# A change to a kernel

A Trainium2 kernel in raw Bass. Each change is traced through the code before it is run; then its result is given, and at the end why.

## The inputs

From the reference program:

~~~python
kernel_name = 'mk_metaformer_d1_conv_nchw384_r4_fc019b'
~~~

The reference program's inputs, by name, type and shape:

~~~text
x: float32 [1, 96, 48, 48]
L0_conv_w_qkv: float32 [288, 96]
L0_conv_b_qkv: float32 [288]
L0_conv_w_dw: float32 [288, 1, 3, 3]
L0_conv_b_dw: float32 [288]
L0_conv_w_proj: float32 [96, 96]
L0_conv_b_proj: float32 [96]
L0_conv_temperature: float32 [8, 1, 1]
L0_conv_a1: float32 [1]
L0_conv_a2: float32 [1]
L0_conv_a3: float32 [1]
L0_conv_a4: float32 [1]
L0_ffn_gate_w: float32 [96, 4]
L0_ffn_gate_b: float32 [4]
L0_ffn_w1: float32 [4, 96, 384]
L0_ffn_b1: float32 [4, 384]
L0_ffn_w2: float32 [4, 384, 96]
L0_ffn_b2: float32 [4, 96]
~~~

## The kernel

This version passes the check below. Parts that the changes do not touch are left out, as marked.

~~~python
import concourse.bass as bass
from concourse import mybir
from contextlib import ExitStack
F32 = mybir.dt.float32
F32R = mybir.dt.float32r
BF16 = mybir.dt.bfloat16
I32 = mybir.dt.int32
ALU = mybir.AluOpType
ACT = mybir.ActivationFunctionType
AX = mybir.AxisListType
C = 96
IMG = 48
TOK = IMG * IMG
POOL = IMG // 2
PIX = POOL * POOL
PAD = POOL + 2
HEADS = 8
DH = C // HEADS
KEEP = (DH // 2, DH * 2 // 3, DH * 3 // 4, DH * 4 // 5)
E = 4
HID = 4 * C
HT = HID // 128
NH = E * HT
CH = 384
NCH = TOK // CH
TPC = CH // 128
NT = TOK // 128
# ... lines 28 to 33 stand in the diff
HP = PIX // 2
P_QKV = 0
P_PROJ = P_QKV + 3 * C
P_GATE = P_PROJ + C
P_DW = P_GATE + E
P_BDW = P_DW + 27
P_BPROJ = P_BDW + 3
P_TEMP = P_BPROJ + 1
P_A = P_TEMP + 1
# ... lines 43 to 57 stand in the diff
            return ctx.enter_context(nc.sbuf_tensor(name, shape, dt))
        def sem(name):
            return ctx.enter_context(nc.semaphore(name))
        psum = ctx.enter_context(nc.psum_tensor("psum", [128, 8 * BANK], F32))
        def bank(b, rows=C, cols=BANK, at=0):
            return psum[0:rows, b * BANK + at:b * BANK + at + cols]
        xs = sb("xs", [C, TOK])
# ... lines 65 to 82 stand in the diff
        var = sb("var", [128, NT])
# ... lines 84 to 91 stand in the diff
        vc = sb("vc", [C, PIX])
        diag = sb("diag", [C, 9 * C])
        sqj = sb("sqj", [C, PIX])
        ssq = sb("ssq", [C, 2])
        n2 = sb("n2", [C, 2])
        n2h = sb("n2h", [C, 2])
        n2t = sb("n2t", [C, 2])
# ... lines 99 to 106 left out
        equal = sb("equal", [C, DH * DH])
        rank = sb("rank", [C, DH])
        kept = sb("kept", [C, 4 * DH])
        ksum = sb("ksum", [C, 4])
        coef = sb("coef", [C, 4])
        att = sb("att", [C, DH])
        att_blk = sb("att_blk", [C, C])
# ... lines 114 to 124 stand in the diff
        gateT = sb("gateT", [128, TOK], BF16)
        gb = sb("gb", [C, 2 * CH])
        hf = sb("hf", [128, 2 * 2 * CH])
# ... lines 128 to 137 stand in the diff
        w_split = sem("w_split")
        dve_chain = sem("dve_chain")
# ... lines 140 to 149 stand in the diff
        nmax_done, exp_done = sem("nmax_done"), sem("exp_done")
        att_ready, attT_done, attT_copied = sem("att_ready"), sem("attT_done"), sem("attT_copied")
# ... lines 152 to 159 stand in the diff
        out_done = sem("out_done")
        block = ctx.enter_context(nc.Block())
        def padded(g):
            return pooled[:, g * PAD * PAD:(g + 1) * PAD * PAD].rearrange("p (a b) -> p a b", b=PAD)
        def tap(g, t, r0=0, rows=POOL):
            dy, dx = divmod(t, 3)
            return padded(g)[:, r0 + dy:r0 + dy + rows, dx:dx + POOL]
        def grid(ap):
            return ap.rearrange("p (a b) -> p a b", b=POOL)
        def cols(ap, c, n=CH):
# ... lines 170 to 179 stand in the diff
                sp.wait_ge(acc_done, c * E + E)
                sp.dma_start(out[:, bass.ds(c * CH, CH)], cols(xs, c)).then_inc(out_done, 16)
            sp.wait_ge(out_done, 16 * NCH)
        @block.gpsimd
        def _(pool):
            chain = [0]
            def link(ins):
# ... lines 187 to 249 stand in the diff
                act.wait_ge(av_done, b + 1)
                act.activation(go[:, b * HP:(b + 1) * HP], bank(6 + b, cols=HP), ACT.Gelu).then_inc(gelu_o, 1)
            for b in range(2):
# ... lines 253 to 267 stand in the diff
                        act.activation(cols(gb, e % 2), bank(6 + e % 2, cols=CH), ACT.Copy).then_inc(gb_copied, 1)
            def chunk(c, first=False):
                for p in range(NPAIR):
                    act.wait_ge(l1_done, c * NPAIR + p + 1)
                    if not (first and p < 2):
                        act.wait_ge(h_split, 2 * (c * NPAIR + p - 1))
                    act.activation(cols(hf, p % 2, 2 * CH).rearrange("p (j n) -> p j n", n=CH),
# ... lines 275 to 282 stand in the diff
                                           psum[0:3 * E, (6 + b % 2) * BANK:(6 + b % 2) * BANK + 384].bitcast(BF16),
                                           ACT.Copy).then_inc(gT_copied, 1)
                    if p >= LAG:
                        gates(c, p - LAG)
                    elif not first:
                        gates(c - 1, p - LAG + NPAIR)
            chunk(0, True)
            with act.Fori(1, NCH) as c:
                chunk(c)
            for q in range(NPAIR - LAG, NPAIR):
                gates(NCH - 1, q)
        @block.vector
        def _(dve):
            chain = [0]
            def link(ins):
                chain[0] += 1
                ins.then_inc(dve_chain, 1)
                dve.wait_ge(dve_chain, chain[0])
            def rsqrt(y, v, nh, t):
                link(dve.tensor_scalar(y.bitcast(I32), v.bitcast(I32), -0.5, 1597463007.0, ALU.mult, ALU.add))
                link(dve.tensor_scalar(nh, v, -0.5, None, ALU.mult))
                for _ in range(3):
# ... lines 305 to 331 stand in the diff
                        "p (a y b x) -> p a b y x", y=2, b=POOL, x=2)
# ... lines 333 to 350 stand in the diff
            dve.tensor_tensor(rqt[:, :], rnorm[:, 0:1], pars[0:C, P_TEMP:P_TEMP + 1], ALU.mult).then_inc(rnorm_done, 1)
            dve.wait_ge(rnorm_done, 1)
            dve.wait_ge(rk_spread, 1)
            link(dve.tensor_tensor(rk_blk[:, :], bank(1, cols=C), cst[0:C, K_BLK:K_BLK + C], ALU.mult))
            dve.wait_ge(score_done, 1)
            link(dve.scalar_tensor_tensor(sc_blk[:, :], bank(0, cols=C), rqt[:, 0:1], rk_blk[:, :], ALU.mult, ALU.mult))
            link(dve.tensor_reduce(sc[:, :], sc_blk[:, :].rearrange("p (h d) -> p d h", d=DH), AX.X, ALU.add))
            dve.tensor_reduce(nmax[:, :], sc[:, :], AX.X, ALU.max, negate=True).then_inc(nmax_done, 1)
            other = sc[:, :].unsqueeze(1).broadcast_to([C, DH, DH])
            own = sc[:, :].unsqueeze(2).broadcast_to([C, DH, DH])
            sq3 = lambda t: t[:, :].rearrange("p (i j) -> p i j", j=DH)
            dve.tensor_tensor(sq3(above), other, own, ALU.is_gt)
            link(dve.tensor_tensor(sq3(equal), other, own, ALU.is_equal))
            link(dve.tensor_tensor(equal[:, :], equal[:, :], cst[0:C, K_TRI:K_TRI + DH * DH], ALU.mult))
            link(dve.tensor_tensor(above[:, :], above[:, :], equal[:, :], ALU.add))
            link(dve.tensor_reduce(rank[:, :], sq3(above), AX.X, ALU.add))
            dve.wait_ge(exp_done, 1)
            for i, k in enumerate(KEEP):
                ins = dve.scalar_tensor_tensor(kept[:, i * DH:(i + 1) * DH], rank[:, :], float(k), ex[:, :],
                                               ALU.is_lt, ALU.mult, accum_out=ksum[:, i:i + 1])
            link(ins)
            link(dve.reciprocal(coef[:, :], ksum[:, :]))
            link(dve.tensor_tensor(coef[:, :], coef[:, :], pars[0:C, P_A:P_A + 4], ALU.mult))
            link(dve.tensor_scalar(att[:, :], kept[:, 0:DH], coef[:, 0:1], None, ALU.mult))
            for i in range(1, 4):
                link(dve.scalar_tensor_tensor(att[:, :], kept[:, i * DH:(i + 1) * DH], coef[:, i:i + 1], att[:, :],
                                              ALU.mult, ALU.add))
            dve.tensor_tensor(att_blk[:, :].rearrange("p (h d) -> p h d", d=DH),
                              att[:, :].unsqueeze(1).broadcast_to([C, HEADS, DH]),
                              cst[0:C, K_BLK:K_BLK + C].rearrange("p (h d) -> p h d", d=DH),
# ... lines 381 to 399 stand in the diff
                link(dve.reciprocal(gm[:, :], gm[:, :]))
                link(dve.tensor_tensor(g3(gs), g3(ge), per_e(gm), ALU.mult))
# ... lines 402 to 413 stand in the diff
                link(dve.tensor_scalar(gm[:, :], gm[:, :], 1e-9, None, ALU.add))
                link(dve.reciprocal(gm[:, :], gm[:, :]))
                link(dve.tensor_tensor(g3(gate), g3(gate), per_e(gm), ALU.mult))
                part = gparts[:, :].rearrange("p (t k e) -> p t k e", k=3, e=E)
                link(dve.tensor_copy(part[:, :, 0], g3(gate)))
                link(dve.tensor_tensor(g3(gs), g3(gate), part[:, :, 0], ALU.subtract))
                link(dve.tensor_copy(part[:, :, 1], g3(gs)))
                dve.tensor_tensor(part[:, :, 2], g3(gs), part[:, :, 1], ALU.subtract).then_inc(gparts_done, 1)
            def outputs(c, q):
                for e in range(E):
                    if last_pair(e) == q:
# ... lines 425 to 428 left out
                        dve.scalar_tensor_tensor(cols(yg, e % 2), bank(4 + e % 2, cols=CH),
                                                 pars[0:C, P_B2 + e:P_B2 + e + 1], cols(gb, e % 2),
                                                 ALU.add, ALU.mult).then_inc(y_gated, 1)
            def chunk(c, first=False):
                for p in range(NPAIR):
                    n = c * NPAIR + p
                    dve.wait_ge(gelu_done, n + 1)
                    if not (first and p < HB):
                        dve.wait_ge(l2_done, 2 * (n - HB + 1))
                    h = cols(hf, p % 2, 2 * CH)
                    hi, lo = cols(h_hi, p % HB, 2 * CH), cols(h_lo, p % HB, 2 * CH)
# ... lines 440 to 446 stand in the diff
                    elif not first:
                        outputs(c - 1, p - LAG + NPAIR)
            chunk(0, True)
            with dve.Fori(1, NCH) as c:
                chunk(c)
            for q in range(NPAIR - LAG, NPAIR):
# ... lines 453 to 502 stand in the diff
                    if n >= 4:
                        pe.wait_ge(pool_done, n - 3)
# ... lines 505 to 525 stand in the diff
                                start=(j == 0), stop=(j == TB - 1))
            ins.then_inc(score_done, 1)
            pe.wait_ge(rnorm_done, 1)
            pe.matmul(bank(1, cols=C), rnorm[:, 1:2].broadcast_to([C, C]), ident[0:C, 0:C],
                      start=True, stop=True).then_inc(rk_spread, 1)
# ... lines 531 to 537 stand in the diff
            for b in range(2):
# ... lines 539 to 552 stand in the diff
                    w = slice(j * 128, (j + 1) * 128)
                    pe.matmul(o, w1_hi[:, w], cols(xn_hi, c), start=True, stop=False)
                    pe.matmul(o, w1_hi[:, w], cols(xn_lo, c), start=False, stop=False)
                    ins = pe.matmul(o, w1_lo[:, w], cols(xn_hi, c), start=False, stop=True)
# ... lines 557 to 563 stand in the diff
                                  start=True, stop=True).then_inc(gb_done, 1)
                pe.wait_ge(h_split, 2 * (c * NPAIR + q + 1))
                for j in (2 * q, 2 * q + 1):
                    e, t = divmod(j, HT)
                    if t == 0 and not (isinstance(c, int) and c == 0 and e < 2):
                        pe.wait_ge(y_gated, c * E + e - 1)
                    o = bank(4 + e % 2, cols=CH)
                    w = slice(j * C, (j + 1) * C)
                    at = (q % HB) * 2 * CH + (j % 2) * CH
                    pe.matmul(o, w2_hi[:, w], h_hi[:, at:at + CH], start=(t == 0), stop=False)
                    pe.matmul(o, w2_hi[:, w], h_lo[:, at:at + CH], start=False, stop=False)
                    ins = pe.matmul(o, w2_lo[:, w], h_hi[:, at:at + CH], start=False, stop=(t == HT - 1))
                    ins.then_inc(l2_done, 1)
            def chunk(c, first=False):
                for p in range(NPAIR):
# ... lines 579 to 585 stand in the diff
                                pe.wait_ge(gT_copied, 1)
                            dst = psum[0:3 * E, (6 + b % 2) * BANK:(6 + b % 2) * BANK + 384].bitcast(BF16)
                            for t in range(6):
                                k = b * 6 + t
# ... lines 590 to 602 stand in the diff
                chunk(c)
            for q in range(NPAIR - LAG, NPAIR):
                second_product(NCH - 1, q)
def _constants():
# ... lines 607 to 617 stand in the diff
           L0_ffn_gate_w, L0_ffn_gate_b, L0_ffn_w1, L0_ffn_b1, L0_ffn_w2, L0_ffn_b2):
    import numpy as np
    import concourse.bacc as bacc
    from concourse import mybir as mb
    from concourse.bass_utils import run_bass_kernel_spmd as run
    f = lambda a: np.ascontiguousarray(np.asarray(a))
    par = np.zeros((C + 1, P_END), np.float32)
    par[:C, P_QKV:P_QKV + 3 * C] = f(L0_conv_w_qkv).T
    par[C, P_QKV:P_QKV + 3 * C] = f(L0_conv_b_qkv)
    par[:C, P_PROJ:P_PROJ + C] = f(L0_conv_w_proj).T
    par[:C, P_GATE:P_GATE + E] = f(L0_ffn_gate_w)
    par[C, P_GATE:P_GATE + E] = f(L0_ffn_gate_b)
    par[:C, P_DW:P_DW + 27] = f(L0_conv_w_dw).reshape(3, C, 9).transpose(1, 0, 2).reshape(C, 27)
    par[:C, P_BDW:P_BDW + 3] = f(L0_conv_b_dw).reshape(3, C).T
    par[:C, P_BPROJ] = f(L0_conv_b_proj)
    par[:C, P_TEMP] = np.repeat(f(L0_conv_temperature).reshape(-1), DH)
    for i, a in enumerate((L0_conv_a1, L0_conv_a2, L0_conv_a3, L0_conv_a4)):
        par[:C, P_A + i] = f(a)[0]
# ... lines 636 to 646 stand in the diff
    out = nc.dram_tensor("out", (C, TOK), mb.dt.float32, kind="ExternalOutput").ap()
    build(nc, *args, out)
    r = run(nc, [arrays], core_ids=[0])
    return r.results[0]["out"].reshape(1, C, IMG, IMG)
~~~

## The check

Each version is built for the chip and then run in the instruction-level simulator with its race detector on. The run must end, and the outputs must be finite and agree with the reference within bounds. A version can fail by a data race, a semaphore race, a deadlock, NaN or inf, wrong values, a read of memory that it has not written, or a refusal by the build. The simulator fills memory that was never written with NaN and refuses most reads of bytes that still belong to an earlier tile. The race detector takes semaphore waits and drains, with what follows from them, as order. Queue order serves between TensorE's matmuls and transposes, except in the row-tile case below; on another engine it does not order a compute instruction's write after an earlier compute instruction's read, whatever the distance. It also counts as data races, when nothing orders them, two engines on one PSUM bank and 32-partition quadrant, reads included; two matmuls from different row tiles of one tiling mode into one bank and quadrant; and two Pool instructions in which different Q7 cores both read or both write the same 16 partitions, the cores being counted from each operand's start partition. A wait on an engine's compute instruction covers its earlier compute instructions. Most reads of SBUF or PSUM bytes last written under another tensor's name are refused, padding included.

## Change 1, to the kernel above

~~~diff
--- before.py
+++ after.py
@@ -28,6 +28,7 @@
 HALF = NCH // 2
 NPAIR = NH // 2
 LAG = 2
+GATE_STEP = 2
 HB = 3
 BANK = 512
 TB = PIX // C
@@ -43,15 +44,13 @@
 P_B2 = P_A + 4
 P_END = P_B2 + E
 K_ID = 0
-K_CEN = K_ID + 128
-K_BLK = K_CEN + C
+K_BLK = K_ID + 128
 K_TRI = K_BLK + C
 K_TRIE = K_TRI + DH * DH
-K_SEL = K_TRIE + E * E
-K_END = K_SEL + E * C
+K_END = K_TRIE + E * E
 def last_pair(e):
     return (HT * e + HT - 1) // 2
-def build(nc, x, par, b1, w1, w2, const, out):
+def build(nc, x, xt, par, b1, w1, w2, const, sel, out):
     ctx = ExitStack()
     with ctx:
         def sb(name, shape, dt=F32):
@@ -65,18 +64,20 @@
         pars = sb("pars", [C + 1, P_END])
         cst = sb("cst", [128, K_END])
         ident = cst[:, K_ID:K_ID + 128]
-        ident_r = sb("ident_r", [128, 128], F32R)
         ident_b = sb("ident_b", [128, 128], BF16)
         sel_b = sb("sel_b", [128, E * C], BF16)
-        mean_w = sb("mean_w", [C, 1])
+        sels = sb("sels", [3 * E, E * C])
+        gate_r = sb("gate_r", [C + 1, 2 * E], F32R)
         w1s = sb("w1s", [C + 1, E * HID])
         w1_hi = sb("w1_hi", [C + 1, E * HID], F32R)
         w1_lo = sb("w1_lo", [C + 1, E * HID], F32R)
         w2s = sb("w2s", [128, NH * C])
         w2_hi = sb("w2_hi", [128, NH * C], F32R)
         w2_lo = sb("w2_lo", [128, NH * C], F32R)
-        xc = sb("xc", [C, TOK])
-        sq = sb("sq", [C, TOK])
+        xT = sb("xT", [128, NT * C])
+        xnT = sb("xnT", [128, NT * C])
+        stats = sb("stats", [128, NT * 6])
+        mv = sb("mv", [128, NT * 2])
         xn = sb("xn", [C + 1, TOK])
         xn_hi = sb("xn_hi", [C + 1, TOK], F32R)
         xn_lo = sb("xn_lo", [C + 1, TOK], F32R)
@@ -84,8 +85,6 @@
         seed = sb("seed", [128, NT])
         nhalf = sb("nhalf", [128, NT])
         newton = sb("newton", [128, NT])
-        rs_hi = sb("rs_hi", [128, NT], F32R)
-        rs_lo = sb("rs_lo", [128, NT], F32R)
         pooled = sb("pooled", [C, 3 * PAD * PAD])
         qkc = sb("qkc", [C, 2 * PIX])
         qkT = sb("qkT", [C, 2 * PIX])
@@ -114,11 +113,12 @@
         attT = sb("attT", [C, C])
         go = sb("go", [C, PIX])
         pr = sb("pr", [C, PIX])
+        g8 = sb("g8", [128, NT * 2 * E])
+        vprod = sb("vprod", [C, 2 * PIX])
         gs = sb("gs", [128, NT * E])
         gm = sb("gm", [128, NT])
         ge = sb("ge", [128, NT * E])
         gcmp = sb("gcmp", [128, NT * E * E])
-        geq = sb("geq", [128, NT * E * E])
         grank = sb("grank", [128, NT * E])
         gate = sb("gate", [128, NT * E])
         gparts = sb("gparts", [128, NT * 3 * E], BF16)
@@ -128,10 +128,13 @@
         h_hi = sb("h_hi", [128, HB * 2 * CH], F32R)
         h_lo = sb("h_lo", [128, HB * 2 * CH], F32R)
         yg = sb("yg", [C, 2 * CH])
-        x_in = [sem(f"x_in{i}") for i in range(3)]
+        x_in = sem("x_in")
+        xt_in = [sem(f"xt_in{i}") for i in range(2)]
+        sel_in = sem("sel_in")
         par_in, cst_in, w1_in, w2_in = sem("par_in"), sem("cst_in"), sem("w1_in"), sem("w2_in")
         ones_set = sem("ones_set")
         rows_set = sem("rows_set")
+        lastrow_set = sem("lastrow_set")
         ident_set = sem("ident_set")
         diag_set = sem("diag_set")
         sel_set = sem("sel_set")
@@ -140,10 +143,13 @@
         act_chain = sem("act_chain")
         pool_chain = sem("pool_chain")
         ln = [{n: sem(f"ln{i}_{n}") for n in
-               ("centred", "xc", "sq", "var", "rstd", "spread", "xn")} for i in range(2)]
+               ("stats", "normed", "turned", "xn")} for i in range(2)]
+        x2T_done = sem("x2T_done")
+        gate_split = sem("gate_split")
         qkv_done, pool_done = sem("qkv_done"), sem("pool_done")
-        conv_done = sem("conv_done")
-        vconv_done, v_ready = sem("vconv_done"), sem("v_ready")
+        kconv_done, k_ready = sem("kconv_done"), sem("k_ready")
+        qtap_done, qconv_done = sem("qtap_done"), sem("qconv_done")
+        vprod_done, v_ready = sem("vprod_done"), sem("v_ready")
         ssq_done, rnorm_done = sem("ssq_done"), sem("rnorm_done")
         qkT_done, qkT_copied = sem("qkT_done"), sem("qkT_copied")
         rk_spread, score_done = sem("rk_spread"), sem("score_done")
@@ -152,8 +158,8 @@
         av_done, gelu_o, proj_done, proj_ready = sem("av_done"), sem("gelu_o"), sem("proj_done"), sem("proj_ready")
         x2_ready = sem("x2_ready")
         split_hi, split_lo = sem("split_hi"), sem("split_lo")
-        gscore_done, gsub_done, gexp_done, gparts_done = (
-            sem("gscore_done"), sem("gsub_done"), sem("gexp_done"), sem("gparts_done"))
+        gscore_done, gscore_copied, gsub_done, gexp_done, gparts_done = (
+            sem("gscore_done"), sem("gscore_copied"), sem("gsub_done"), sem("gexp_done"), sem("gparts_done"))
         gT_done, gT_copied = sem("gT_done"), sem("gT_copied")
         l1_done, gelu_done, h_split, l2_done = sem("l1_done"), sem("gelu_done"), sem("h_split"), sem("l2_done")
         gb_done, gb_copied, y_gated, acc_done = sem("gb_done"), sem("gb_copied"), sem("y_gated"), sem("acc_done")
@@ -170,10 +176,12 @@
             return ap[:, bass.ds(c * n, n)]
         @block.sync
         def _(sp):
-            third = TOK // 3
-            sp.dma_start(xs[:, 0:third], x[:, 0:third]).then_inc(x_in[0], 16)
+            hw = NT // 2 * C
+            sp.dma_start(xT[:, 0:hw], xt[:, 0:hw]).then_inc(xt_in[0], 16)
             sp.dma_start(pars[:, :], par).then_inc(par_in, 16)
-            sp.dma_start(xs[:, 2 * third:], x[:, 2 * third:]).then_inc(x_in[2], 16)
+            sp.dma_start(w1s[0:C, :].rearrange("p (e h) -> p e h", e=E),
+                         w1.rearrange("e d h -> d e h")).then_inc(w1_in, 16)
+            sp.dma_start(w1s[C:C + 1, :], b1).then_inc(w1_in, 16)
             sp.dma_start(w2s[:, :].rearrange("p (j d) -> p j d", d=C),
                          w2.rearrange("e (t p) d -> p (e t) d", p=128)).then_inc(w2_in, 16)
             with sp.Fori(0, NCH) as c:
@@ -187,63 +195,89 @@
                 chain[0] += 1
                 ins.then_inc(pool_chain, 1)
                 pool.wait_ge(pool_chain, chain[0])
-            pool.memset(mean_w[:, :], 1.0 / C).then_inc(ones_set, 1)
             pool.memset(pooled[:, :], 0.0).then_inc(ones_set, 1)
             pool.memset(gateT[:, :].bitcast(F32), 0.0).then_inc(ones_set, 1)
             pool.wait_ge(par_in, 16)
             pool.wait_ge(cst_in, 16)
             for t in range(9):
                 pool.tensor_scalar(diag[:, t * C:(t + 1) * C], ident[0:C, 0:C],
-                                   pars[0:C, P_DW + 18 + t:P_DW + 19 + t], None, ALU.mult).then_inc(diag_set, 1)
-            pool.tensor_copy(sel_b[:, :], cst[:, K_SEL:K_SEL + E * C]).then_inc(sel_set, 1)
+                                   pars[0:C, P_DW + 9 + t:P_DW + 10 + t], None, ALU.mult).then_inc(diag_set, 1)
+            pool.memset(sel_b[:, :].bitcast(F32), 0.0).then_inc(sel_set, 1)
+            pool.wait_ge(sel_set, 1)
+            pool.wait_ge(sel_in, 16)
+            pool.tensor_copy(sel_b[0:3 * E, :], sels[:, :]).then_inc(sel_set, 1)
+            pool.wait_ge(sel_set, 2)
+            pool.wait_ge(gate_split, 1)
+            pool.tensor_tensor(gate_r[:, E:2 * E], pars[:, P_GATE:P_GATE + E], gate_r[:, 0:E].bitcast(F32),
+                               ALU.subtract).then_inc(gate_split, 1)
+            pool.wait_ge(gate_split, 2)
+            pool.memset(xn_hi[C:C + 1, :].bitcast(F32), 1.0).then_inc(lastrow_set, 1)
+            pool.memset(xn_lo[C:C + 1, :].bitcast(F32), 0.0).then_inc(lastrow_set, 1)
+            pool.wait_ge(lastrow_set, 2)
+            for t in range(1, 9):
+                pool.wait_ge(vprod_done, t + 1)
+                if t >= 2:
+                    pool.wait_ge(v_ready, t - 1)
+                pool.tensor_tensor(vc[:, :], vc[:, :], vprod[:, (t % 2) * PIX:(t % 2 + 1) * PIX],
+                                   ALU.add).then_inc(v_ready, 1)
+            pool.wait_ge(v_ready, 8)
             pool.wait_ge(w_split, 2)
             pool.tensor_tensor(w1_lo[:, :], w1s[:, :], w1_hi[:, :].bitcast(F32), ALU.subtract).then_inc(w_split, 1)
             pool.tensor_tensor(w2_lo[:, :], w2s[:, :], w2_hi[:, :].bitcast(F32), ALU.subtract).then_inc(w_split, 1)
-            for c in range(NCH):
-                pool.wait_ge(split_hi, c + 1)
-                pool.tensor_tensor(cols(xn_lo, c)[0:C], cols(xn, c)[0:C], cols(xn_hi, c)[0:C].bitcast(F32),
-                                   ALU.subtract).then_inc(split_lo, 1)
+            pool.wait_ge(w_split, 4)
             for c in range(NCH):
                 for e in range(E):
                     pool.wait_ge(y_gated, c * E + e + 1)
                     if e:
                         pool.wait_ge(acc_done, c * E + e)
                     pool.tensor_tensor(cols(xs, c), cols(xs, c), cols(yg, e % 2), ALU.add).then_inc(acc_done, 1)
-        def ln_scalar(act, i, ready):
-            s = ln[i]
-            for c in range(NCH):
-                act.wait_ge(s["centred"], c + 1)
-                act.activation(cols(xc, c), bank(ready[c % 2], cols=CH), ACT.Copy).then_inc(s["xc"], 1)
-                act.activation(cols(sq, c), bank(ready[c % 2], cols=CH), ACT.Square).then_inc(s["sq"], 1)
         @block.scalar
         def _(act):
-            third = TOK // 3
+            hw = NT // 2 * C
             act.dma_start(cst[:, :], const).then_inc(cst_in, 16)
-            act.dma_start(xs[:, third:2 * third], x[:, third:2 * third]).then_inc(x_in[1], 16)
-            act.dma_start(w1s[0:C, :].rearrange("p (e h) -> p e h", e=E),
-                          w1.rearrange("e d h -> d e h")).then_inc(w1_in, 16)
-            act.dma_start(w1s[C:C + 1, :], b1).then_inc(w1_in, 16)
+            act.dma_start(xT[:, hw:], xt[:, hw:]).then_inc(xt_in[1], 16)
+            act.dma_start(sels[:, :], sel).then_inc(sel_in, 16)
+            act.dma_start(xs[:, :], x).then_inc(x_in, 16)
             act.wait_ge(cst_in, 16)
-            act.activation(ident_r[:, :], ident, ACT.Copy).then_inc(ident_set, 1)
             act.activation(ident_b[:, :], ident, ACT.Copy).then_inc(ident_set, 1)
-            ln_scalar(act, 0, (0, 1))
-            act.wait_ge(w1_in, 32)
-            act.activation(w1_hi[:, :], w1s[:, :], ACT.Copy).then_inc(w_split, 1)
-            act.wait_ge(w2_in, 16)
-            act.activation(w2_hi[:, :], w2s[:, :], ACT.Copy).then_inc(w_split, 1)
-            for n, g in enumerate((1, 0)):
-                act.wait_ge(conv_done, n + 1)
-                act.activation(sqj[:, :], qkc[:, g * PIX:(g + 1) * PIX], ACT.Square,
-                               accum_out=ssq[:, g:g + 1]).then_inc(ssq_done, 1)
-                act.wait_ge(ssq_done, n + 1)
-                for b in range(2):
-                    act.wait_ge(qkT_done, 2 * n + b + 1)
-                    act.activation(qkT[:, g * PIX + b * HP:g * PIX + (b + 1) * HP],
-                                   bank(4 + 2 * g + b, cols=HP), ACT.Copy).then_inc(qkT_copied, 1)
-            for b in range(2):
-                act.wait_ge(vconv_done, b + 1)
-                act.activation(vc[:, b * HP:(b + 1) * HP], bank(2 + b, cols=HP), ACT.Identity,
-                               bias=pars[0:C, P_BDW + 2:P_BDW + 3]).then_inc(v_ready, 1)
+            act.wait_ge(par_in, 16)
+            act.activation(gate_r[:, 0:E], pars[:, P_GATE:P_GATE + E], ACT.Copy).then_inc(gate_split, 1)
+            for c in range(NCH):
+                act.wait_ge(ln[0]["turned"], c + 1)
+                act.activation(cols(xn, c)[0:C], bank(4 + c % 2, cols=CH), ACT.Copy).then_inc(ln[0]["xn"], 1)
+            act.wait_ge(pool_done, 6)
+            for t in range(9):
+                w = pars[0:C, P_DW + 18 + t:P_DW + 19 + t]
+                if t == 0:
+                    act.activation(grid(vc[:, :]), tap(2, t), ACT.Identity, scale=w,
+                                   bias=pars[0:C, P_BDW + 2:P_BDW + 3]).then_inc(vprod_done, 1)
+                else:
+                    if t >= 3:
+                        act.wait_ge(v_ready, t - 2)
+                    act.activation(grid(vprod[:, (t % 2) * PIX:(t % 2 + 1) * PIX]), tap(2, t), ACT.Copy,
+                                   scale=w).then_inc(vprod_done, 1)
+                if t == 2:
+                    act.wait_ge(w1_in, 32)
+                    act.activation(w1_hi[:, :], w1s[:, :], ACT.Copy).then_inc(w_split, 1)
+                if t == 4:
+                    act.wait_ge(w2_in, 16)
+                    act.activation(w2_hi[:, :], w2s[:, :], ACT.Copy).then_inc(w_split, 1)
+            for b in range(2):
+                act.wait_ge(kconv_done, b + 1)
+                act.activation(qkc[:, PIX + b * HP:PIX + (b + 1) * HP], bank(2 + b, cols=HP), ACT.Identity,
+                               bias=pars[0:C, P_BDW + 1:P_BDW + 2]).then_inc(k_ready, 1)
+            act.wait_ge(k_ready, 2)
+            act.activation(sqj[:, :], qkc[:, PIX:], ACT.Square, accum_out=ssq[:, 1:2]).then_inc(ssq_done, 1)
+            for b in range(2):
+                act.wait_ge(qkT_done, b + 1)
+                act.activation(qkT[:, PIX + b * HP:PIX + (b + 1) * HP], bank(6 + b, cols=HP),
+                               ACT.Copy).then_inc(qkT_copied, 1)
+            act.wait_ge(qconv_done, 2)
+            act.wait_ge(ssq_done, 1)
+            act.activation(sqj[:, :], qkc[:, 0:PIX], ACT.Square, accum_out=ssq[:, 0:1]).then_inc(ssq_done, 1)
+            for b in range(2):
+                act.wait_ge(qkT_done, b + 3)
+                act.activation(qkT[:, b * HP:(b + 1) * HP], bank(4 + b, cols=HP), ACT.Copy).then_inc(qkT_copied, 1)
             act.wait_ge(nmax_done, 1)
             act.activation(ex[:, :], sc[:, :], ACT.Exp, bias=nmax[:, 0:1]).then_inc(exp_done, 1)
             for b in range(2):
@@ -253,15 +287,16 @@
                 act.wait_ge(proj_done, b + 1)
                 act.activation(pr[:, b * HP:(b + 1) * HP], bank(b, cols=HP), ACT.Identity,
                                bias=pars[0:C, P_BPROJ:P_BPROJ + 1]).then_inc(proj_ready, 1)
-            ln_scalar(act, 1, (4, 5))
             for c in range(NCH):
-                act.wait_ge(ln[1]["xn"], c + 1)
-                act.activation(cols(xn_hi, c), cols(xn, c), ACT.Copy).then_inc(split_hi, 1)
+                act.wait_ge(ln[1]["turned"], c + 1)
+                act.activation(cols(xn_hi, c)[0:C], bank(c % 2, cols=CH), ACT.Copy).then_inc(split_hi, 1)
+            act.wait_ge(gscore_done, 1)
+            act.activation(g8[:, :], bank(4, 128, NT * 2 * E), ACT.Copy).then_inc(gscore_copied, 1)
             act.wait_ge(gsub_done, 1)
             act.activation(ge[:, :], gs[:, :], ACT.Exp).then_inc(gexp_done, 1)
             def gates(c, q):
                 for e in range(E):
-                    if last_pair(e) - 1 == q:
+                    if last_pair(e) == q:
                         act.wait_ge(gb_done, c * E + e + 1)
                         if not (isinstance(c, int) and c == 0 and e < 2):
                             act.wait_ge(y_gated, c * E + e - 1)
@@ -275,8 +310,8 @@
                                    psum[:, (p % 2) * 2 * BANK:(p % 2 + 1) * 2 * BANK]
                                    .rearrange("p (j n) -> p j n", n=BANK)[:, :, 0:CH],
                                    ACT.Gelu).then_inc(gelu_done, 1)
-                    if first and p == 0:
-                        act.wait_ge(ones_set, 3)
+                    if first and p == GATE_STEP:
+                        act.wait_ge(ones_set, 2)
                         for b in range(3):
                             act.wait_ge(gT_done, b + 1)
                             act.activation(gateT[0:3 * E, b * 768:(b + 1) * 768],
@@ -305,27 +340,31 @@
                     link(dve.tensor_tensor(t, y, y, ALU.mult))
                     link(dve.tensor_tensor(t, t, nh, ALU.mult))
                     link(dve.scalar_tensor_tensor(y, t, 1.5, y, ALU.add, ALU.mult))
-            def ln_vector(i, eps, spread_banks):
-                s = ln[i]
+            def ln_vector(i, eps, src, ready):
                 for half in range(2):
-                    w = HALF * TPC
-                    z = slice(half * w, (half + 1) * w)
-                    dve.wait_ge(s["var"], half + 1)
-                    link(dve.tensor_scalar(var[:, z], bank(2 + half, 128, w), eps, None, ALU.add))
+                    tiles = range(half * NT // 2, (half + 1) * NT // 2)
+                    z = slice(half * NT // 2, (half + 1) * NT // 2)
+                    for k in tiles:
+                        ready(k)
+                        ins = dve.bn_stats(stats[:, k * 6:(k + 1) * 6], src(k))
+                    link(ins)
+                    for k in tiles:
+                        ins = dve.bn_aggr(mv[:, 2 * k:2 * k + 2], stats[:, k * 6:(k + 1) * 6])
+                    link(ins)
+                    link(dve.tensor_scalar(var[:, z], mv[:, :].rearrange("p (t k) -> p t k", k=2)[:, z, 1], eps,
+                                           None, ALU.add))
                     rsqrt(seed[:, z], var[:, z], nhalf[:, z], newton[:, z])
-                    link(dve.tensor_copy(rs_hi[:, z], seed[:, z]))
-                    dve.tensor_tensor(rs_lo[:, z], seed[:, z], rs_hi[:, z].bitcast(F32),
-                                      ALU.subtract).then_inc(s["rstd"], 1)
-                    for c in range(half * HALF, (half + 1) * HALF):
-                        dve.wait_ge(s["spread"], c + 1)
-                        dve.wait_ge(s["xc"], c + 1)
-                        dve.tensor_tensor(cols(xn, c)[0:C], bank(spread_banks[c % 2], cols=CH), cols(xc, c),
-                                          ALU.mult).then_inc(s["xn"], 1)
+                    for k in tiles:
+                        dve.tensor_scalar(xnT[:, k * C:(k + 1) * C], src(k), mv[:, 2 * k:2 * k + 1],
+                                          seed[:, k:k + 1], ALU.subtract, ALU.mult).then_inc(ln[i]["normed"], 1)
+            def x_arrives(k):
+                if k % (NT // 2) == 0:
+                    dve.wait_ge(xt_in[k // (NT // 2)], 16)
             dve.memset(xn[C:C + 1, :], 1.0).then_inc(rows_set, 1)
-            dve.memset(xn_lo[C:C + 1, :].bitcast(F32), 0.0).then_inc(rows_set, 1)
-            ln_vector(0, 1e-6, (4, 5))
+            ln_vector(0, 1e-6, lambda k: xT[:, k * C:(k + 1) * C], x_arrives)
             n = 0
-            for g in (1, 0, 2):
+            dve.wait_ge(ones_set, 1)
+            for g in (2, 1, 0):
                 for c in range(NCH):
                     dve.wait_ge(qkv_done, n + 1)
                     src = bank((6, 7, 0, 1)[n % 4], cols=CH).rearrange(
@@ -333,18 +372,18 @@
                     dve.tensor_reduce(padded(g)[:, 1 + 4 * c:5 + 4 * c, 1:1 + POOL], src, AX.XY,
                                       ALU.max).then_inc(pool_done, 1)
                     n += 1
-            for n, g in enumerate((1, 0)):
-                dve.wait_ge(pool_done, 6 * (n + 1))
-                o = grid(qkc[:, g * PIX:(g + 1) * PIX])
-                link(dve.tensor_scalar(o, tap(g, 0), pars[0:C, P_DW + 9 * g:P_DW + 9 * g + 1],
-                                       pars[0:C, P_BDW + g:P_BDW + g + 1], ALU.mult, ALU.add))
-                for t in range(1, 9):
-                    ins = dve.scalar_tensor_tensor(o, tap(g, t), pars[0:C, P_DW + 9 * g + t:P_DW + 9 * g + t + 1],
-                                                   o, ALU.mult, ALU.add)
-                    if t < 8:
-                        link(ins)
+            dve.wait_ge(pool_done, 18)
+            for t in range(9):
+                w = pars[0:C, P_DW + t:P_DW + t + 1]
+                for b in range(2):
+                    o = grid(qkc[:, b * HP:(b + 1) * HP])
+                    i = tap(0, t, b * POOL // 2, POOL // 2)
+                    if t == 0:
+                        ins = dve.tensor_scalar(o, i, w, pars[0:C, P_BDW:P_BDW + 1], ALU.mult, ALU.add)
                     else:
-                        ins.then_inc(conv_done, 1)
+                        dve.wait_ge(qtap_done, 2 * (t - 1) + b + 1)
+                        ins = dve.scalar_tensor_tensor(o, i, w, o, ALU.mult, ALU.add)
+                    ins.then_inc(qtap_done if t < 8 else qconv_done, 1)
             dve.wait_ge(ssq_done, 2)
             link(dve.tensor_scalar(n2[:, :], ssq[:, :], 1e-24, None, ALU.max))
             rsqrt(rnorm[:, :], n2[:, :], n2h[:, :], n2t[:, :])
@@ -381,19 +420,28 @@
                               ALU.mult).then_inc(att_ready, 1)
             dve.wait_ge(attT_done, 1)
             dve.tensor_copy(attT[:, :], bank(4, cols=C)).then_inc(attT_copied, 1)
+            dve.wait_ge(x_in, 16)
             for b in range(2):
                 dve.wait_ge(proj_ready, b + 1)
                 xv = xs[:, b * TOK // 2:(b + 1) * TOK // 2].rearrange("p (a y b x) -> p y a b x", y=2, b=POOL, x=2)
                 pv = grid(pr[:, b * HP:(b + 1) * HP]).unsqueeze(3).broadcast_to([C, POOL // 2, POOL, 2])
                 for y in range(2):
                     dve.tensor_tensor(xv[:, y], xv[:, y], pv, ALU.add).then_inc(x2_ready, 1)
-            ln_vector(1, 1e-5, (6, 7))
+            def x2_arrives(k):
+                if k % TPC == 0:
+                    dve.wait_ge(x2T_done, k // TPC + 1)
+            ln_vector(1, 1e-5, lambda k: bank(2 + k // TPC, 128, C, at=k % TPC * C), x2_arrives)
+            for c in range(NCH):
+                dve.wait_ge(split_hi, c + 1)
+                dve.tensor_tensor(cols(xn_lo, c)[0:C], bank(c % 2, cols=CH), cols(xn_hi, c)[0:C].bitcast(F32),
+                                  ALU.subtract).then_inc(split_lo, 1)
             g3 = lambda t: t[:, :].rearrange("p (t e) -> p t e", e=E)
             per_e = lambda t: t[:, :].unsqueeze(2).broadcast_to([128, NT, E])
-            dve.wait_ge(gscore_done, 1)
-            link(dve.tensor_reduce(gm[:, :], bank(4, 128, NT * E).rearrange("p (t e) -> p t e", e=E), AX.X, ALU.max))
-            dve.tensor_tensor(g3(gs), bank(4, 128, NT * E).rearrange("p (t e) -> p t e", e=E), per_e(gm),
-                              ALU.subtract).then_inc(gsub_done, 1)
+            g8v = g8[:, :].rearrange("p (t k e) -> p t k e", k=2, e=E)
+            dve.wait_ge(gscore_copied, 1)
+            link(dve.tensor_tensor(g3(gs), g8v[:, :, 0], g8v[:, :, 1], ALU.add))
+            link(dve.tensor_reduce(gm[:, :], g3(gs), AX.X, ALU.max))
+            dve.tensor_tensor(g3(gs), g3(gs), per_e(gm), ALU.subtract).then_inc(gsub_done, 1)
             def gate_steps():
                 dve.wait_ge(gexp_done, 1)
                 link(dve.tensor_reduce(gm[:, :], g3(ge), AX.X, ALU.add))
@@ -402,12 +450,11 @@
                 g4 = lambda t: t[:, :].rearrange("p (t i j) -> p t i j", i=E, j=E)
                 gother = g3(gs).unsqueeze(2).broadcast_to([128, NT, E, E])
                 gown = g3(gs).unsqueeze(3).broadcast_to([128, NT, E, E])
-                tri = cst[:, K_TRIE:K_TRIE + E * E].unsqueeze(1).broadcast_to([128, NT, E * E])
-                dve.tensor_tensor(g4(gcmp), gother, gown, ALU.is_gt)
-                link(dve.tensor_tensor(g4(geq), gother, gown, ALU.is_equal))
-                g16 = lambda t: t[:, :].rearrange("p (t i) -> p t i", i=E * E)
-                link(dve.tensor_tensor(g16(geq), g16(geq), tri, ALU.mult))
-                link(dve.tensor_tensor(gcmp[:, :], gcmp[:, :], geq[:, :], ALU.add))
+                link(dve.tensor_tensor(g4(gcmp), gother, gown, ALU.is_gt))
+                for i in range(1, E):
+                    ins = dve.tensor_tensor(g4(gcmp)[:, :, i, 0:i], gother[:, :, i, 0:i], gown[:, :, i, 0:i],
+                                            ALU.is_ge)
+                link(ins)
                 link(dve.tensor_reduce(grank[:, :], g4(gcmp), AX.X, ALU.add))
                 link(dve.scalar_tensor_tensor(gate[:, :], grank[:, :], 2.0, gs[:, :], ALU.is_lt, ALU.mult))
                 link(dve.tensor_reduce(gm[:, :], g3(gate), AX.X, ALU.add))
@@ -440,7 +487,7 @@
                     dve.tensor_copy(hi, h).then_inc(h_split, 1)
                     dve.wait_ge(h_split, 2 * n + 1)
                     dve.tensor_tensor(lo, h, hi.bitcast(F32), ALU.subtract).then_inc(h_split, 1)
-                    if first and p == 0:
+                    if first and p == 1:
                         gate_steps()
                     if p >= LAG:
                         outputs(c, p - LAG)
@@ -453,50 +500,21 @@
                 outputs(NCH - 1, q)
         @block.tensor
         def _(pe):
-            def ln_tensor(i, src_ready, centre_banks, spread_banks):
-                s = ln[i]
-                def spread(c):
+            def turn_back(i, banks, read):
+                for c in range(NCH):
                     if c >= 2:
-                        pe.wait_ge(s["xn"], c - 1)
+                        pe.wait_ge(read, c - 1)
                     for t in range(TPC):
                         k = c * TPC + t
-                        o = bank(spread_banks[c % 2], cols=128, at=t * 128)
-                        pe.matmul(o, rs_hi[:, k:k + 1].broadcast_to([128, C]), ident_r[:, :], start=(t == 0), stop=False, skip_group_check=True)
-                        ins = pe.matmul(o, rs_lo[:, k:k + 1].broadcast_to([128, C]), ident_r[:, :], start=False, stop=True, skip_group_check=True)
-                    ins.then_inc(s["spread"], 1)
-                def stats(c):
-                    pe.wait_ge(s["sq"], c + 1)
-                    for t in range(TPC):
-                        k = c * TPC + t
-                        ins = pe.matmul(bank(2 + c // HALF, 128, 1, at=k % (HALF * TPC)),
-                                        sq[:, k * 128:(k + 1) * 128], mean_w[:, :], start=True, stop=True)
-                    if c % HALF == HALF - 1:
-                        ins.then_inc(s["var"], 1)
-                for c in range(NCH):
-                    src_ready(c)
-                    if c >= 2:
-                        pe.wait_ge(s["sq"], c - 1)
-                    pe.matmul(bank(centre_banks[c % 2], cols=CH), cst[0:C, K_CEN:K_CEN + C], cols(xs, c),
-                              start=True, stop=True).then_inc(s["centred"], 1)
-                    if c >= 1:
-                        stats(c - 1)
-                    if c == HALF + 1:
-                        pe.wait_ge(s["rstd"], 1)
-                        for cc in range(2):
-                            spread(cc)
-                stats(NCH - 1)
-                spread(2)
-                pe.wait_ge(s["rstd"], 2)
-                for c in range(HALF, NCH):
-                    spread(c)
+                        pe.wait_ge(ln[i]["normed"], k + 1)
+                        ins = pe.transpose(bank(banks[c % 2], cols=128, at=t * 128), xnT[:, k * C:(k + 1) * C], ident)
+                    ins.then_inc(ln[i]["turned"], 1)
             pe.wait_ge(cst_in, 16)
+            turn_back(0, (4, 5), ln[0]["xn"])
             pe.wait_ge(par_in, 16)
-            pe.wait_ge(ones_set, 3)
-            pe.wait_ge(rows_set, 2)
-            pe.wait_ge(ident_set, 2)
-            ln_tensor(0, lambda c: pe.wait_ge(x_in[c // 2], 16), (0, 1), (4, 5))
+            pe.wait_ge(rows_set, 1)
             n = 0
-            for g in (1, 0, 2):
+            for g in (2, 1, 0):
                 for c in range(NCH):
                     if n < NCH:
                         pe.wait_ge(ln[0]["xn"], c + 1)
@@ -505,21 +523,25 @@
                     pe.matmul(bank((6, 7, 0, 1)[n % 4], cols=CH), pars[:, P_QKV + g * C:P_QKV + (g + 1) * C],
                               cols(xn, c), start=True, stop=True).then_inc(qkv_done, 1)
                     n += 1
-            pe.wait_ge(pool_done, 18)
+            pe.wait_ge(pool_done, 12)
             pe.wait_ge(diag_set, 9)
             for b in range(2):
                 for t in range(9):
                     ins = pe.matmul(bank(2 + b, cols=HP), diag[:, t * C:(t + 1) * C],
-                                    tap(2, t, b * POOL // 2, POOL // 2), start=(t == 0), stop=(t == 8))
-                ins.then_inc(vconv_done, 1)
-            for n, g in enumerate((1, 0)):
-                pe.wait_ge(conv_done, n + 1)
-                for b in range(2):
-                    for t in range(TB // 2):
-                        j = b * (TB // 2) + t
-                        ins = pe.transpose(bank(4 + 2 * g + b, cols=C, at=t * C),
-                                           qkc[:, g * PIX + j * C:g * PIX + (j + 1) * C], ident[0:C, 0:C])
-                    ins.then_inc(qkT_done, 1)
+                                    tap(1, t, b * POOL // 2, POOL // 2), start=(t == 0), stop=(t == 8))
+                ins.then_inc(kconv_done, 1)
+            def turn(g, b):
+                for t in range(TB // 2):
+                    at = g * PIX + b * HP + t * C
+                    ins = pe.transpose(bank(4 + 2 * g + b, cols=C, at=t * C), qkc[:, at:at + C], ident[0:C, 0:C])
+                ins.then_inc(qkT_done, 1)
+            pe.wait_ge(pool_done, 18)
+            for b in range(2):
+                pe.wait_ge(k_ready, b + 1)
+                turn(1, b)
+            for b in range(2):
+                pe.wait_ge(qconv_done, b + 1)
+                turn(0, b)
             pe.wait_ge(qkT_copied, 4)
             for j in range(TB):
                 ins = pe.matmul(bank(0, cols=C), qkT[:, j * C:(j + 1) * C], qkT[:, PIX + j * C:PIX + (j + 1) * C],
@@ -531,7 +553,7 @@
             pe.wait_ge(att_ready, 1)
             pe.transpose(bank(4, cols=C), att_blk[:, :], ident[0:C, 0:C]).then_inc(attT_done, 1)
             pe.wait_ge(attT_copied, 1)
-            pe.wait_ge(v_ready, 2)
+            pe.wait_ge(v_ready, 8)
             for b in range(2):
                 pe.matmul(bank(6 + b, cols=HP), attT[:, :], vc[:, b * HP:(b + 1) * HP],
                           start=True, stop=True).then_inc(av_done, 1)
@@ -539,14 +561,24 @@
                 pe.wait_ge(gelu_o, b + 1)
                 pe.matmul(bank(b, cols=HP), pars[0:C, P_PROJ:P_PROJ + C], go[:, b * HP:(b + 1) * HP],
                           start=True, stop=True).then_inc(proj_done, 1)
-            ln_tensor(1, lambda c: pe.wait_ge(x2_ready, 2 * (c // HALF + 1)), (4, 5), (6, 7))
-            pe.wait_ge(ln[1]["xn"], NCH)
+            for c in range(NCH):
+                pe.wait_ge(x2_ready, 2 * (c // HALF + 1))
+                for t in range(TPC):
+                    k = c * TPC + t
+                    ins = pe.transpose(bank(2 + c, 128, C, at=t * C), xs[:, k * 128:(k + 1) * 128], ident[0:C, 0:C])
+                ins.then_inc(x2T_done, 1)
+            turn_back(1, (0, 1), split_lo)
+            pe.wait_ge(split_lo, NCH)
+            pe.wait_ge(lastrow_set, 2)
+            pe.wait_ge(gate_split, 2)
             for k in range(NT):
-                ins = pe.matmul(bank(4, 128, E, at=k * E), xn[:, k * 128:(k + 1) * 128],
-                                pars[:, P_GATE:P_GATE + E], start=True, stop=True)
+                w = slice(k * 128, (k + 1) * 128)
+                pe.matmul(bank(4, 128, 2 * E, at=k * 2 * E), xn_hi[:, w], gate_r[:, :], start=True, stop=False,
+                          skip_group_check=True)
+                ins = pe.matmul(bank(4, 128, E, at=k * 2 * E), xn_lo[:, w], gate_r[:, 0:E], start=False, stop=True,
+                                skip_group_check=True)
             ins.then_inc(gscore_done, 1)
             pe.wait_ge(w_split, 4)
-            pe.wait_ge(split_lo, NCH)
             def first_product(c, p):
                 for j in (2 * p, 2 * p + 1):
                     o = bank(2 * (p % 2) + j % 2, 128, CH)
@@ -557,7 +589,7 @@
                 ins.then_inc(l1_done, 1)
             def second_product(c, q):
                 for e in range(E):
-                    if last_pair(e) - 1 == q:
+                    if last_pair(e) == q:
                         if not (isinstance(c, int) and c == 0 and e < 2):
                             pe.wait_ge(gb_copied, c * E + e - 1)
                         pe.matmul(bank(6 + e % 2, cols=CH), sel_b[:, e * C:(e + 1) * C], cols(gateT, c),
@@ -579,7 +611,11 @@
                     if not (first and p < 2):
                         pe.wait_ge(gelu_done, c * NPAIR + p - 1)
                     first_product(c, p)
-                    if first and p == 0:
+                    if p >= LAG:
+                        second_product(c, p - LAG)
+                    elif not first:
+                        second_product(c - 1, p - LAG + NPAIR)
+                    if first and p == GATE_STEP:
                         pe.wait_ge(gparts_done, 1)
                         for b in range(3):
                             if b == 2:
@@ -590,13 +626,8 @@
                                 ins = pe.transpose(dst[:, t * 128:(t + 1) * 128],
                                                    gparts[:, k * 3 * E:(k + 1) * 3 * E], ident_b[:, :])
                             ins.then_inc(gT_done, 1)
-                    if first and p == LAG:
                         pe.wait_ge(gT_copied, 3)
-                    if p >= LAG:
-                        second_product(c, p - LAG)
-                    elif not first:
-                        second_product(c - 1, p - LAG + NPAIR)
-            pe.wait_ge(sel_set, 1)
+            pe.wait_ge(sel_set, 2)
             pe.wait_ge(gsub_done, 1)
             chunk(0, True)
             with pe.Fori(1, NCH) as c:
@@ -607,11 +638,9 @@
     import numpy as np
     k = np.zeros((128, K_END), np.float32)
     k[:, K_ID:K_ID + 128] = np.eye(128)
-    k[:C, K_CEN:K_CEN + C] = np.eye(C) - 1.0 / C
     k[:C, K_BLK:K_BLK + C] = np.kron(np.eye(HEADS), np.ones((DH, DH)))
     k[:, K_TRI:K_TRI + DH * DH] = np.tril(np.ones((DH, DH)), -1).reshape(-1)
     k[:, K_TRIE:K_TRIE + E * E] = np.tril(np.ones((E, E)), -1).reshape(-1)
-    k[:3 * E, K_SEL:K_SEL + E * C] = np.tile(np.repeat(np.eye(E), C, axis=1), (3, 1))
     return k
 def kernel(x, L0_conv_w_qkv, L0_conv_b_qkv, L0_conv_w_dw, L0_conv_b_dw, L0_conv_w_proj, L0_conv_b_proj,
            L0_conv_temperature, L0_conv_a1, L0_conv_a2, L0_conv_a3, L0_conv_a4,
@@ -636,11 +665,13 @@
     par[:C, P_B2:P_B2 + E] = f(L0_ffn_b2).T
     arrays = {
         "x": f(x).reshape(C, TOK),
+        "xt": f(f(x).reshape(C, NT, 128).transpose(2, 1, 0)).reshape(128, NT * C),
         "par": par,
         "b1": f(L0_ffn_b1).reshape(1, E * HID),
         "w1": f(L0_ffn_w1),
         "w2": f(L0_ffn_w2),
         "consts": _constants(),
+        "sel": np.tile(np.repeat(np.eye(E, dtype=np.float32), C, axis=1), (3, 1)),
     }
     nc = bacc.Bacc("TRN2", target_bir_lowering=False, num_devices=1)
     args = [nc.dram_tensor(n, a.shape, mb.dt.float32, kind="ExternalInput").ap() for n, a in arrays.items()]
~~~

### Trace

1. The diff in order.
- Constants: `GATE_STEP`; `K_CEN` and `K_SEL` dropped; `build` gains `xt`, `sel`.
- Tensors: `xT`, `xnT`, `stats`, `mv`, `sels`, `gate_r`, `g8`, `vprod` in; `xc`, `sq`, `ident_r`, `mean_w`, `rs_*`, `geq` out.
- Semaphores: `x_in` single, `xt_in`, `sel_in`, `lastrow_set`, `x2T_done`, `gate_split`, `k_ready`, `qtap_done`, `vprod_done`, and others.
- SP and ACT: DMAs redistributed.
- Pool: k weights in `diag`, `sel_b` in two writes, gate low part, last rows, v taps summed, split loop removed.
- ACT: xn copies (banks 4,5), v products, k evacuation, `g8`; gates one pair later.
- DVE: `bn_stats` layer norm, q convolution by halves, `xn_lo`, gate ranks.
- PE: `turn_back`, order (2,1,0), k convolution, x2 transposes in banks 2 to 7, gate matmuls, moved gate transposes.
- Host: `xt` and `sel` arrays.

2. Arguments and space. The dictionary gives x, xt, par, b1, w1, w2, consts, sel, matching `build`. `xt` is (128, 18, 96) flattened, matching `xT[:, k*C:(k+1)*C]`. Bytes per partition added: 6912*2+432+144+576+4608+1536+32 = 21152. Removed: 18432+512+4+144+1152+1920 = 22164. Space shrinks.

3. First layer norm. DVE waits on `xt_in[0]` at k=0 and `xt_in[1]` at k=9; halves are 9*96=864 columns each. The last `bn_stats` and the last `bn_aggr` of each half are linked, and a wait on an engine's compute instruction covers its earlier compute instructions. `rsqrt` links before `tensor_scalar` reads `seed` and `mv`. PE waits `normed` k+1 per tile. Bank 4 is reused at c=2 after `ln0_xn` 1, so ACT has read it. Row C of `xn` is covered by `rows_set` 1.

4. Removed waits. PE no longer waits on `ident_set`; who orders `ident_b`? ACT writes it before the xn copies that PE waits on, so it is covered. `gateT` zeros: the Pool memset is the second `ones_set` increment, and ACT waits for 2 before writing rows 0:12. PE then waits `gT_copied` 3. The `pooled` memset is the first increment, and DVE waits 1 before pooling. Both increments are Pool's, in order.

5. Order (2,1,0). `pool_done` 6 means g=2 is complete, which ACT needs for `tap(2,t)`; 12 covers `tap(1,t)` on PE; 18 covers `tap(0,t)` on DVE. Weights match: offset 18 on ACT, 9 in `diag`, 0 on DVE. PE queues all 18 projections first, gated by `pool_done` n-3, and DVE serves these without waiting on the convolutions.

6. v sum. ACT t=0 writes `vc`; t=1 uses slot 1, t=2 slot 0. t=3 reuses slot 1 after `v_ready` 1, which is Pool's t=1. t=8 reuses slot 0 after `v_ready` 6, Pool's t=6. Pool t waits `vprod_done` t+1, and from t=2 also its own previous addition. PE waits `v_ready` 8. Can Pool be stuck earlier? It needs `sel_in` and `gate_split` 1, both issued by ACT before the v loop. No cycle.

7. Pool cores. The memset of `xn_hi[C:C+1]` starts at partition 96, so core 0 writes there, whereas the `gate_r` subtraction over 97 partitions has core 6 write it. Is this a race? `pool.wait_ge(gate_split, 2)` stands between. The second memset uses the same core, and `lastrow_set` 2 is waited before the next full operation. The Trainium skill on GPSIMD asks for a wait on the producer's completion semaphore before a Pool instruction reads what a different core wrote, and such a wait is present here. The later 97-partition `w1_lo` write follows `v_ready` 8, and `w_split` 4 follows it.

8. q convolution. At t=1, b=0 the wait is 1; b=1 waits 2; t=8 waits 15 and 16. Exactly 16 `qtap_done` increments exist, and each wait names the previous write of the same half. The final two increment `qconv_done`. Rows are 12 each, 12*24=288=HP.

9. k and transposes. PE writes banks 2,3; ACT reads each after `kconv_done`. `turn(1,b)` uses banks 6,7 after `pool_done` 18; `turn(0,b)` uses 4,5, already read as xn. Columns are g*576+b*288+t*96 with t to 2. ACT reads them with `qkT_done` 1,2 then 3,4. `sqj` is rewritten only after `ssq_done` 1. Score bank 0 was freed at `pool_done` 18.

10. Second layer norm. c=0..5 fills banks 2..7, 288 columns each. Banks 2,3 were evacuated before `k_ready`, 4 before `attT_copied`, 6,7 before `gelu_o` 2. c<3 needs x2 columns below 1152, exactly half 0, with `x2_ready` 2; c≥3 waits 4. DVE updates `xs` only after `x_in` 16. Could a bank 1 read by ACT for `proj_done` 2 meet the turn back? PE's c=3 wait on `x2_ready` 4 comes first. `turn_back(1)` needs `split_lo` 1 at c=2; DVE reaches that after finishing all `normed`, and the transposes of c=0 and c=1 are already queued. ACT reads bank c%2, then DVE reads it after `split_hi`: never both at once on one c, and bank reuse waits for DVE.

11. Gate matmuls. `gate_r` is [97,8], output 8 columns at k*8, 144 in all. The first has start=True, then 4 columns accumulate xn_lo times hi. By the Trainium skill on PSUM, start clears bits but keeps data, so completed k columns survive. Rows: xn_hi row 96 is 1 and xn_lo row 96 is 0 by `lastrow_set`; `gate_split` 2 covers weights. ACT copies bank 4, DVE follows `gscore_copied`, and PE waits `gsub_done` before bank 4 is used by the FFN.

12. Gate ranks. `is_gt` everywhere, link, then `is_ge` for j<i, i=1..3: the same tie rule as the old lower triangle. The last overwrite is linked before the reduction. ACT has finished reading `gs` before `gexp_done`.

13. Pipeline. HT=3: last pairs are 1,2,4,5. At chunk 0, p=2, `second_product(0,0)` has no gate broadcast, so banks 6,7 are free for the gate transposes afterwards. DVE gives `gparts_done` at p=1, needing `gelu_done` 2 and `gexp_done` 1. ACT handles `gT_done` at p=2; the third transpose waits `gT_copied` 1. At p=3, DVE waits `l2_done` 2, issued at PE p=2. Then e=0 is broadcast at q=1, copied by ACT and gated by DVE at the same step, after the pair's GELU and split. e=2 at q=4 waits `gb_copied` 1 and `y_gated` 1, both from q=1. Chunk 1, e=0 at p=3 waits `gb_copied` 3, from q=4 of chunk 0. Last trip c=5 drains q=4,5 on all engines. No cycle. Some wait lines of `outputs` are left out and unchanged.

14. Forecast: no fault found. The riskiest accesses are the Pool row writes at partition 96, closed by `pool.wait_ge(gate_split, 2)` and `pool.wait_ge(lastrow_set, 2)`, and the split-precision gate, whose dropped term is only lo times lo. The version should pass.

Verdict before the run: it passes the check (chance of passing: 83 in 100).

### Result

The version passed the check.

## Why change 1 passed

A near version failed with a data race:

~~~text
RaceCondition: Single-core race (core 0)
READ(xs) without proper synchronization with prior op WRITE(xs) that updates x_in to 16, but this READ only waited on x_in >= 0. The prior op is SDMA packets on HWDGE queue of Activation (qActDynamicHW) engines 0,1,2,3,4,5,6,7,8,9,10,11,12,13,14,15 (#3 on engine 0).
Prior Instruction I-202 : ACT DMACopy out=[dt.float32@xs_set:[[2304, 96], [1, 2304]]] in=[dt.float32@x_set:[[2304, 96], [1, 2304]]] queue=qActDynamicHW mode=Copy oob_is_err=True cce_op=AluOpType.bypass single_packet=False ant_dge_precooked=True  update:S[x_in]+=16
[cut]
~~~

From that version to this one:

~~~diff
--- before.py
+++ after.py
@@ -421,4 +421,5 @@
             dve.wait_ge(attT_done, 1)
             dve.tensor_copy(attT[:, :], bank(4, cols=C)).then_inc(attT_copied, 1)
+            dve.wait_ge(x_in, 16)
             for b in range(2):
                 dve.wait_ge(proj_ready, b + 1)
~~~

The easiest place to break was the load of `xs`. The old kernel loaded it in thirds, and its first PE layer norm waited through `pe.wait_ge(x_in[c // 2], 16)`, so later users of `xs` inherited that order.

Now the first layer norm reads `xT`, guarded by `xt_in`, and the PE wait is gone. `xs` arrives by one ACT DMA, `act.dma_start(xs[:, :], x).then_inc(x_in, 16)`. Its first compute use is the DVE add `dve.tensor_tensor(xv[:, y], xv[:, y], pv, ALU.add)`. Its other wait, `proj_ready`, covers ACT's compute, not the DMA data, which lands on its own.

The line `dve.wait_ge(x_in, 16)` before that loop is the only printed wait on `x_in`. The near version lacks exactly it, and the message reports a READ of `xs` that "only waited on x_in >= 0" against I-202, the ACT copy. The reader is cut from the message; it is likely that DVE add.

PE's transposes of `xs` follow through `x2_ready`. Pool's final adds and SP's stores follow through the later chain.

The rule comes from the message and from the Trainium skill's DMA page: data has landed only once the full increment of 16 has arrived. A chip run of either version: not run.

The trace in hindsight. The forecast was right. Step 10 holds the deciding fact: "DVE updates `xs` only after `x_in` 16". It is one clause, and step 14 ranks the partition 96 writes and the gate as riskier. The removed `x_in` waits on PE are not listed in any step. The simulator pass settles, for the checker, the doubts on Pool core order, the bank reuse in step 10, the shared gate bank and the delayed pipeline. Step 13 leaned on left-out waits in `outputs`, and said so.

To carry over. When a change gives an early stage its own copy of the input and drops that stage's DMA wait, find the first remaining use of the original buffer and check that its engine waits for the full DMA increment or inherits that order from an engine that did, and that the later users follow.
